# A change to a kernel

A Trainium2 kernel in raw Bass. Each change is traced through the code before it is run; then its result is given, and at the end why.

## The inputs

From the reference program:

~~~python
kernel_name = 'mk_audio_tower_d2_tok_audfeat768_r4_2b9d48'
~~~

The reference program's inputs, by name, type and shape:

~~~text
x: float32 [64, 256, 192]
L0_tok_w: float32 [192, 192]
L0_attn_time_decay: float32 [192]
L0_attn_time_first: float32 [192]
L0_attn_time_mix_k: float32 [1, 1, 192]
L0_attn_time_mix_v: float32 [1, 1, 192]
L0_attn_time_mix_r: float32 [1, 1, 192]
L0_attn_Wk: float32 [192, 192]
L0_attn_Wv: float32 [192, 192]
L0_attn_Wr: float32 [192, 192]
L0_attn_Wo: float32 [192, 192]
L0_ffn_in_weight: float32 [768, 192]
L0_ffn_in_bias: float32 [768]
L0_ffn_out_weight: float32 [768, 192]
L1_attn_Wq: float32 [192, 192]
L1_attn_Wk: float32 [192, 192]
L1_attn_bk: float32 [192]
L1_attn_Wv: float32 [192, 192]
L1_attn_bv: float32 [192]
L1_attn_gq: float32 [192]
L1_attn_gk: float32 [192]
L1_attn_Wo: float32 [192, 192]
L1_attn_bo: float32 [192]
L1_ffn_router_w: float32 [8, 192]
L1_ffn_w1: float32 [8, 192, 768]
L1_ffn_b1: float32 [8, 768]
L1_ffn_w2: float32 [8, 768, 192]
L1_ffn_b2: float32 [8, 192]
~~~

## The kernel

This version passes the check below. Parts that the changes do not touch are left out, as marked.

~~~python
from contextlib import ExitStack
import concourse.bass as bass
from concourse import mybir
ALU = mybir.AluOpType
ACT = mybir.ActivationFunctionType
AX = mybir.AxisListType
F32 = mybir.dt.float32
F32R = mybir.dt.float32r
BF16 = mybir.dt.bfloat16
U32 = mybir.dt.uint32
I32 = mybir.dt.int32
P = 128
# ... lines 13 to 17 left out
        self.engine, self.sem, self.per_round = engine, sem, per_round
# ... lines 19 to 28 left out
def build_tower(nc, a, out):
    NB, T2, C = a["x"].shape
    T = T2 // 2
    F = a["L0_ffn_upT"].shape[1]
    E = a["L1_ffn_routerT"].shape[1]
    HEADS, HD = 12, C // 12
    KC, CL = 2, C - P
    G = 4
    NG = NB // G
    N = G * T
    SEG, M = G + G // 2, N + N // 2
    SIDES = ((slice(0, G), slice(0, N)), (slice(G, SEG), slice(N, M)))
    FM = F // P
    HJ, HC = 4, HEADS // 4
    ET = 512
    ES = ET // P
    REGION = NB * T + ET
    NF, EH = NB * T * 2 // ET, ET // 2
    NT = NF + E - 1
    MAXT = NB * T // ET
    HB, LB = 2, 4
    CH = 128
    INFO = 8
    ROW = INFO + C + CL
    assert T == P and N == 512 and 2 * CL == P and NT > 2 * LB
    rows_in = nc.dram_tensor("expert_rows_in", (E * REGION + ET, ROW), F32).ap()
    total = out.rearrange("b p c -> (b p) c")
    b1_columns = nc.dram_tensor("b1_columns", (E * P, FM), F32).ap()
    with ExitStack() as ctx:
        def sb(name, shape, dt=F32):
            return ctx.enter_context(nc.sbuf_tensor(name, shape, dt))
        ps = ctx.enter_context(nc.psum_tensor("ps", [P, 8, 512], F32))
# ... lines 61 to 69 left out
        before = sg("before", [P, P], BF16)
# ... lines 71 to 88 left out
        b_up = sg("b_up", [P, FM])
        w_down = sg("w_down", [P, FM, C])
# ... lines 91 to 160 left out
        hid = sg("hid", [P, FM, N])
# ... lines 162 to 186 left out
        mth = buf[0][:, 0:E * MAXT].rearrange("p (e m) -> p e m", m=MAXT)
        tile_i = sg("tile_i", [P, NT], I32)
        pair_i = sg("pair_i", [P, E // 2, 2], I32)
        odd_i = sg("odd_i", [P, E // 2, 2], I32)
        over = buf[1][:, 0:E * MAXT].rearrange("p (e m) -> p e m", m=MAXT)
        over_half = buf[2][:, 0:E * MAXT].rearrange("p (e m) -> p e m", m=MAXT)
        n_less = sg("n_less", [P, E])
        units = sg("units", [P, 2 * E])
        unit_end = sg("unit_end", [P, 2 * E])
        unit = sg("unit", [P, NT])
        place_in = sg("place_in", [P, NT])
        extra = sg("extra", [P, 1])
        extra2 = sg("extra2", [P, 1])
        nth_half = sg("nth_half", [P, E - 1])
        pair = sg("pair", [P, E])
        odd = sg("odd", [P, E])
        is_split = sg("is_split", [P, E - 1])
        is_half = sg("is_half", [P, NT])
        base_f = sg("base_f", [P, NT])
        b1_rows = hid[0:E * FM, 0, 0:P]
        b1_cols = hid[:, 1, 0:E * FM]
        n_tiles = sg("n_tiles", [P, E])
        one_row = sg("one_row", [P, 2 * E])
        passed = hid[:, 0:2, :].rearrange("p m n -> p (m n)")[:, 0:NT * 2 * E].rearrange("p (n e) -> p n e", e=2 * E)
        its = hid[:, 2, 0:NT * E].rearrange("p (n e) -> p n e", e=E)
        exp_f = sg("exp_f", [P, NT])
        off_f = sg("off_f", [P, NT])
        ok_f = sg("ok_f", [P, NT])
        towers.close()
        def ring(depth, name, shape, dt=F32):
            return [sb(f"{name}{b}", shape, dt) for b in range(depth)]
        w1_raw = ring(HB, "w1_raw", [P, 2, F])
        w2_raw = ring(HB, "w2_raw", [P, FM, C])
        eb1 = ring(LB, "eb1", [P, FM])
        eb2 = ring(LB, "eb2", [P, C])
        w1_hi = ring(HB, "w1_hi", [P, 2, F], F32R)
# ... lines 223 to 229 stand in the diff
        ey = ring(HB, "ey", [P, ES, C])
        ex = ring(LB, "ex", [P, ES, ROW])
        etoken = ring(LB, "etoken", [P, ES], U32)
        eweight = ring(LB, "eweight", [P, ES])
        first_is = ring(LB, "first_is", [P, ES])
        names = """tok_in weights_in passed gaps_zeroed ident_ready pool_consts dve_consts
            x_loaded x_diffed dT_psum dT_ready tok_psum tanh_ready
            a_stats a_rstd a_hn a_hT_psum a_hT xr_ready xk_ready xv_ready r_psum k_psum v_psum
            tanh_r_ready k_ready v_ready
            keep_arg keep_ready take_arg take_ready z_ready zexp_ready sy_ready
            oproj_psum h_kept hB_ready
            b_stats b_rstd b_hn b_hT_psum b_hT b_low up_high up_split up_psum hid_ready down_psum hC_ready
            c_stats c_rstd c_hn c_hT_psum c_hT
            res_ready qkv_psum qkv_out qk_stats qk_rstd q_norm k_norm kT_psum kT_ready qT_psum qT_ready
            scores_psum max_ready exp_ready vpad_ready oT_psum oT_ready aproj_psum hF_ready h_stored
            r_stats r_rstd r_hn r_hT_psum r_hT r_twice
# ... lines 246 to 252 stand in the diff
        S = {n: ctx.enter_context(nc.semaphore(n)) for n in names}
        e_w1 = [ctx.enter_context(nc.semaphore(f"e_w1_{b}")) for b in range(HB)]
        e_w2 = [ctx.enter_context(nc.semaphore(f"e_w2_{b}")) for b in range(HB)]
        e_bias = [ctx.enter_context(nc.semaphore(f"e_bias{b}")) for b in range(LB)]
        N_LOADS, SP_LOADS = 42, 33
        W1_LOADS, BIAS_LOADS = 3, 2
        e_rows_in = [ctx.enter_context(nc.semaphore(f"e_rows_in{b}")) for b in range(LB)]
        block = ctx.enter_context(nc.Block())
        def stand_alone(engine):
            engine.sem_inc(S["passed"], 1)
        def filling(g):
            return isinstance(g, int) and g < 3
        def fill_round(i):
            return isinstance(i, int) and 0 <= i < 3
        def after_fill(i):
            return isinstance(i, int) and i == 3
        def wkv_banks(g):
            if not filling(g):
                return dict(r=0, k=0, v=0)
            return dict(r=4, k=0, v=6) if g < 2 else dict(r=6, k=0, v=0)
        def queries_bank(t):
            return ps[:, 7 if t == 0 else 3, 0:HC * P]
        def stages(i):
            if isinstance(i, int):
                return [i - n if 0 <= i - n < NG else None for n in range(-1, 5)]
            return [i - n for n in range(-1, 5)]
        def rounds(engine, round_):
            for i in range(-1, 5):
                round_(i)
            with engine.Fori(5, NG - 1) as i:
                round_(i)
            for i in range(NG - 1, NG + 4):
                round_(i)
        def expert_steps(engine, step, first):
            for j in range(first, LB):
                step((j // LB, j % LB))
# ... lines 289 to 294 left out
        def shift(t, d):
            i, u = t
            i, u = i + (u + d) // LB, (u + d) % LB
            if isinstance(i, int) and not 0 <= LB * i + u < NT:
                return None
            return (i, u)
        def number(t):
            return LB * t[0] + t[1]
        def uses(t):
            return (LB // HB) * t[0] + t[1] // HB + 1
        def at_least(t, n):
            return not isinstance(t[0], int) or number(t) >= n
        def subtiles(t):
            return ES if not isinstance(t[0], int) or number(t) < NF else ES // 2
        def rows_of(t):
            return subtiles(t) * P
        def added(t, d):
            j = number(t) + d + 1
# ... lines 313 to 315 left out
        def chunked(w, ap):
            return [(w[:, 0], ap[0:P]), (w[:, 1], ap[CL:C])]
        def paired(w, ap):
            return [(w[:, 0], ap[0:P]), (w[0:CL, 1], ap[P:C]), (w[CL:P, 1], ap[P:C])]
# ... lines 320 to 324 left out
        def _(sp):
# ... lines 326 to 337 left out
            half = C // 2
            loads += [
                (chan[0:half, :, 0], a["L0_chan"][:, :, 0]),
                (chan[half:P, :, 0], a["L0_chan"][0:P - half, :, 1]),
                (chan[0:CL, :, 1], a["L0_chan"][P - half:half, :, 1]),
                (chan[CL:P, :, 1], a["L0_chan"][P - half:half, :, 1]),
# ... lines 344 to 359 left out
            for n, name in enumerate(("L1_attn_gq", "L1_attn_gk")):
# ... lines 361 to 394 left out
            sp.dma_start(rows_in[E * REGION:E * REGION + ET, :].rearrange("(p s) c -> p s c", s=ES),
                         pad_tile).then_inc(S["pads_stored"], 16)
            sp.wait_ge(S["pads_ready"], 1)
            for e in range(E):
                at = sp.value_load(pad_row[0:1, e:e + 1], min_val=e * REGION, max_val=(e + 1) * REGION - 2 * ET)
                for half in range(2):
                    sp.dma_start(rows_in[bass.ds(at + half * ET, ET), :].rearrange("(p s) c -> p s c", s=ES),
# ... lines 402 to 406 left out
            def load_rows(t):
                j, u = number(t), t[1]
                if at_least(t, LB):
                    sp.wait_ge(S["e_picked"], j - LB + 1)
                    sp.wait_ge(S["e_xT_psum"], j - LB + 1)
# ... lines 412 to 415 left out
            def load_weights(t):
                j, u, b = number(t), t[1], t[1] % HB
                e = sp.value_load(tile_exp[0:1, bass.ds(j, 1)], min_val=0, max_val=E - 1)
                w1 = a["L1_ffn_w1"]
                if at_least(t, HB):
                    sp.wait_ge(S["w_low"], j - HB + 1)
                sp.dma_start(w1_raw[b][:, 0, :], w1[bass.ds(e * C, CH), :]).then_inc(e_w1[b], 16)
                for half in range(2):
                    sp.dma_start(w1_raw[b][half * CL:(half + 1) * CL, 1, :],
                                 w1[bass.ds(e * C + CH, CL), :]).then_inc(e_w1[b], 16)
                if at_least(t, LB):
# ... lines 427 to 430 left out
                if at_least(t, HB):
                    sp.wait_ge(S["w2_split"], j - HB + 1)
# ... lines 433 to 435 left out
            def e_step(t):
                if shift(t, 0):
                    if not at_least(t, 1):
# ... lines 439 to 448 left out
        def _(pe):
            def transposes(src, bank):
                for t in range(G):
                    for k in range(KC):
                        last = nc.tensor.transpose(ps[:, bank + k, t * T:(t + 1) * T],
                                                   src[:, t, k * CL:k * CL + P], ident[:, :])
                return last
            def rest(n):
                return slice(CL * (1 - n), CL * (1 - n) + CL)
# ... lines 458 to 475 left out
            def side(n):
                return slice(CL * n, CL * n + CL)
            def channels_out(bank, w, w_diag, rhs):
                out, half = compact(bank), N // 2
                for n in range(2):
                    nc.tensor.matmul(out[:, n * half:(n + 1) * half], w[:, 0, 0:P], rhs[:, n * half:(n + 1) * half],
                                     start=True, stop=False)
                for n in range(2):
                    nc.tensor.matmul(out[side(n), N:M], w[:, 0, P:C], rhs[:, n * half:(n + 1) * half],
                                     start=False, stop=False)
                for n in range(2):
                    nc.tensor.matmul(out[:, n * half:(n + 1) * half], w[side(n), 1, 0:P], rhs[side(n), N:M],
# ... lines 488 to 515 left out
            def expert_biases():
                pe.wait_ge(S["b1_in"], 16)
                nc.tensor.transpose(ps[0:P, 7, 0:E * FM], b1_rows,
                                    ident[0:E * FM, 0:E * FM]).then_inc(S["b1_psum"], 1)
# ... lines 520 to 563 left out
            def b_mlp_up(g, m):
# ... lines 565 to 567 left out
                if m >= 2:
                    pe.wait_ge(S["hid_ready"], FM * g + m - 1)
                terms = ((up_hi, hTB), (up_hi, hTB_lo), (up_lo, hTB))
                for n, (w, x) in enumerate(terms):
                    nc.tensor.matmul(ps[:, 2 + m % 2, :], w[:, m % 2, m * P:(m + 1) * P], x[:, m % 2, :],
                                     start=(n == 0), stop=False)
                if m % 2:
                    for n, (w, x) in enumerate(terms):
# ... lines 576 to 580 left out
            def b_mlp_down(g, ts):
                pe.wait_ge(S["hid_ready"], FM * g + FM)
                for t in ts:
                    for m in range(FM):
                        last = nc.tensor.matmul(ps[:, 2 + t // 2, (t % 2) * C:(t % 2 + 1) * C],
                                                hid[:, m, t * T:(t + 1) * T], w_down[:, m, :],
                                                start=(m == 0), stop=(m == FM - 1))
                if t == G - 1:
                    last.then_inc(S["down_psum"], 1)
            def c_qkv(g, ts):
                pe.wait_ge(S["c_hT"], g + 1)
                half = C + C // 2
                def o(t, n):
                    return ps[:, 4 + 2 * (t % 2) + n, 0:half]
                for t in ts:
# ... lines 596 to 604 left out
                    nc.tensor.matmul(o(t, 0)[:, C:half], ones_bf[:, :], b_qkv[:, 0:C // 2], start=False, stop=False)
# ... lines 606 to 639 left out
            def c_scores(g, t, half):
                if half == 0:
# ... lines 642 to 644 left out
                else:
                    pe.wait_ge(S["exp_ready"], 2 * (G * g + t - 1) + half + 1)
                for c in range(HC):
                    for j in (2 * half, 2 * half + 1):
                        rows, heads = slice(32 * j, 32 * j + 32), slice(c * P, (c + 1) * P)
# ... lines 650 to 667 left out
            def c_project(g, t):
# ... lines 669 to 673 left out
                for c, rows in enumerate((P, C - P + 1)):
# ... lines 675 to 677 left out
            def r_logits(g):
                pe.wait_ge(S["r_hT"], g + 1)
                for k, rows in enumerate((slice(0, P), rest(0))):
# ... lines 681 to 698 left out
            def fill(gn, ga, gb, gc):
# ... lines 700 to 712 left out
                if gb is not None:
                    for m in range(2, FM):
# ... lines 715 to 759 left out
                if gb is not None: b_mlp_up(gb, 3)
                if gr is not None: r_places(gr)
                if gb is not None: b_mlp_up(gb, 4)
                if gb is not None: b_mlp_up(gb, 5)
                if gc is not None: c_keys(gc, gr)
                if gb is not None: b_mlp_down(gb, (0,))
                if gb is not None: b_mlp_down(gb, (1,))
                if gc is not None: c_queries(gc, 0)
                if gb is not None: b_mlp_down(gb, (2,))
                if gc is not None: c_scores(gc, 0, 0)
                if gc is not None: c_scores(gc, 0, 1)
                if gb is not None: b_mlp_down(gb, (3,))
                if ga is not None: a_project(ga, gn)
                if gc is not None: c_queries(gc, 1, gb)
                if gc is not None: c_scores(gc, 1, 0)
                if gn is not None: a_hidden(gn)
                if gc is not None: c_scores(gc, 1, 1)
                if gc is not None: c_queries(gc, 2, gb)
                if gc is not None: c_values(gc, 0, gb)
                if gc is not None: c_scores(gc, 2, 0)
                if gn is not None and not filling(gn): a_r(gn)
                if gc is not None: c_scores(gc, 2, 1)
            rounds(pe, round_)
            pe.wait_ge(S["slots_ready"], NG)
            counts(NG)
            def e_transposes(t):
                j, u = number(t), t[1]
                pe.wait_ge(e_rows_in[u], (t[0] + 1) * 16)
                if at_least(t, 1):
                    pe.wait_ge(S["x_low"], j)
                    pe.wait_ge(S["e_hid"], FM * (j - 1) + 4)
                for s in range(subtiles(t)):
                    for k in range(2):
                        last = nc.tensor.transpose(ps[:, 2 + k, s * P:(s + 1) * P],
                                                   ex[u][:, s, INFO + k * CH:INFO + (k + 1) * CH], ident[:, :])
                last.then_inc(S["e_xT_psum"], 1)
            def e_up(t):
                j, b, n_rows = number(t), t[1] % HB, rows_of(t)
                pe.wait_ge(S["x_low"], j + 1)
                pe.wait_ge(S["w_high"], j + 1)
# ... lines 800 to 815 stand in the diff
                pe.wait_ge(S["e_hid_low"], FM * j + FM)
                pe.wait_ge(S["w2_split"], j + 1)
                if at_least(t, 1):
                    pe.wait_ge(S["e_y"], j)
                for s in range(subtiles(t)):
                    q = slice(s * P, (s + 1) * P)
                    for m in range(FM):
                        nc.tensor.matmul(ps[:, 4 + s, 0:2 * C], h_hi[b][:, m, q], w2_hl[b][:, m, :],
                                         start=(m == 0), stop=False)
                        last = nc.tensor.matmul(ps[:, 4 + s, 0:C], h_lo[b][:, m, q], w2_hl[b][:, m, 0:C],
                                                start=False, stop=(m == FM - 1))
                last.then_inc(S["e_down_psum"], 1)
            def e_step(t):
                if shift(t, 1):
                    e_up(shift(t, 1))
                if shift(t, 2):
                    e_transposes(shift(t, 2))
                if shift(t, 0):
                    e_down(t)
            expert_steps(pe, e_step, -2)
        @block.scalar
        def _(act):
            def two(bank, rows, cols):
                return ps[0:rows, bank:bank + 2, 0:cols]
            def normalise(dst, src, scale, bias, ts):
                for n, t in enumerate(ts):
                    last = nc.scalar.activation(dst(n), src(n), ACT.Identity, bias=bias[:, t:t + 1],
                                                scale=scale[:, t:t + 1])
                return last
            def ln_out(g, name, dst, src, scale, bias):
                act.wait_ge(S[f"{name}_rstd"], g + 1)
                normalise(lambda t: dst[:, t, :], lambda t: src[:, t, :], scale, bias,
                          range(G)).then_inc(S[f"{name}_hn"], 1)
            def a_out(g):
                act.wait_ge(S["a_rstd"], g + 1)
                normalise(lambda t: hnA[:, t * T:(t + 1) * T], lambda t: hA[:, t, 0:P], rstdA, shiftA, range(G))
                normalise(lambda t: hnA[:, N + t % 2 * T + t // 2 * CL:N + t % 2 * T + (t // 2 + 1) * CL],
# ... lines 853 to 874 left out
            def a_delta(g):
                act.wait_ge(S["dT_psum"], g + 1)
                nc.scalar.activation(dT.rearrange("p (k n) -> p k n", k=KC), two(0, P, N),
                                     ACT.Copy).then_inc(S["dT_ready"], 1)
# ... lines 879 to 882 left out
            def expert_biases():
                act.wait_ge(S["b1_psum"], 1)
                nc.scalar.activation(b1_cols, ps[0:P, 7, 0:E * FM], ACT.Copy).then_inc(S["b1_ready"], 1)
                act.wait_ge(S["b1_ready"], 1)
                act.dma_start(b1_columns.rearrange("(e p) m -> p e m", p=P),
                              b1_cols.rearrange("p (e m) -> p e m", m=FM)).then_inc(S["b1_stored"], 16)
            def a_hidden(g):
                act.wait_ge(S["a_hT_psum"], g + 1)
                nc.scalar.activation(hTA[:, :, 1:T + 1], compact(0).rearrange("p (s t) -> p s t", t=T),
                                     ACT.Copy).then_inc(S["a_hT"], 1)
# ... lines 893 to 895 left out
            def a_kv(g, name, dst):
# ... lines 897 to 901 left out
                nc.scalar.activation(dst[:, :], compact(wkv_banks(g)[name]), ACT.Copy).then_inc(S[f"{name}_ready"], 1)
# ... lines 903 to 911 left out
            def transposed(g, name, dst, bank):
                act.wait_ge(S[f"{name}_hT_psum"], g + 1)
                nc.scalar.activation(dst[:, :, :], two(bank, P, N), ACT.Copy).then_inc(S[f"{name}_hT"], 1)
            def b_gelu(g, m):
                if isinstance(g, int) and g == 0 and m == 0:
                    act.wait_ge(S["b1_stored"], 16)
                act.wait_ge(S["up_psum"], FM * g + m + 1)
                nc.scalar.activation(hid[:, m, :], ps[:, 2 + m % 2, :], ACT.Gelu,
                                     bias=b_up[:, m:m + 1]).then_inc(S["hid_ready"], 1)
            def c_qkv(g, t):
# ... lines 922 to 925 left out
                nc.scalar.activation(qk[:, t, :, :], two(bank, P, C), ACT.Copy)
                nc.scalar.activation(v_s[:, t, :].rearrange("p (two c) -> p two c", two=2),
                                     ps[:, bank:bank + 2, C:C + C // 2], ACT.Copy).then_inc(S["qkv_out"], 1)
            def c_queries(g, t):
                act.wait_ge(S["qT_psum"], G * g + t + 1)
                nc.scalar.activation(qT[:, t % 2, :], queries_bank(t), ACT.Copy).then_inc(S["qT_ready"], 1)
            def c_exps(g, t, half):
                act.wait_ge(S["max_ready"], 2 * (G * g + t) + half + 1)
                for j in (2 * half, 2 * half + 1):
# ... lines 935 to 939 left out
            def c_values(g, t):
                act.wait_ge(S["oT_psum"], G * g + t + 1)
                nc.scalar.activation(oT[:, t % 2, 0, :], ps[:, 2, 0:P], ACT.Copy)
                nc.scalar.activation(oT[0:C - P, t % 2, 1, :], ps[0:C - P, 2, P:2 * P],
                                     ACT.Copy).then_inc(S["oT_ready"], 1)
            def r_twice(g):
                act.wait_ge(S["r_hn"], g + 1)
                nc.scalar.activation(hnR_twice, hnR[:, :, CH:C], ACT.Copy).then_inc(S["r_twice"], 1)
# ... lines 948 to 1008 left out
                if gr is not None: c_values(gr, 2)
                if gc is not None: transposed(gc, "c", hTC, 4)
                if ga is not None: a_kv(ga, "v", v_c)
                if ga is not None: a_take_exp(ga)
                if ga is not None: a_keep_exp(ga)
                if gc is not None: c_qkv(gc, 0)
                if gc is not None: c_qkv(gc, 1)
                if gr is not None: c_values(gr, 3)
                if gb is not None: ln_out(gb, "b", hnB, hB, rstdB, shiftB)
                if gn is not None: a_delta(gn)
                if gc is not None: c_qkv(gc, 2)
                if gc is not None: c_qkv(gc, 3)
                if ga is not None: a_z_exp(ga)
                if gb is not None: transposed(gb, "b", hTB, 2)
                if gr is not None: r_out(gr)
                if gr is not None: transposed(gr, "r", hTC, 4)
                if gb is not None: b_gelu(gb, 0)
                if gb is not None: b_gelu(gb, 1)
                if gr is not None: r_twice(gr)
                if gc is not None: c_k_norm(gc)
                if gb is not None: b_gelu(gb, 2)
                if gb is not None: b_gelu(gb, 3)
            loads = [
                *chunked(up_raw, a["L0_ffn_upT"]),
                (b_up[:, :], a["L0_ffn_bias"]),
                (w_down[:, :, :], a["L0_ffn_out_weight"].rearrange("(m p) n -> p m n", p=P)),
                (w_ao[:, 0, :], a["L1_attn_WoT"][0:P, :]),
                (w_ao[0:C - P, 1, :], a["L1_attn_WoT"][P:C, :]),
                (w_ao[C - P:C - P + 1, 1, :], row(a["L1_attn_bo"])),
                *chunked(w_router, a["L1_ffn_routerT"]),
            ]
            for dst, src in loads:
                act.dma_start(dst, src).then_inc(S["weights_in"], 16)
            assert len(loads) == N_LOADS - SP_LOADS, len(loads)
            rounds(act, round_)
            def e_weights(t):
                b = t[1] % HB
# ... lines 1046 to 1052 stand in the diff
                if at_least(t, HB):
                    act.wait_ge(S["e_up_psum"], FM * (number(t) - HB + 1))
                nc.scalar.activation(x_hl[b][:, :, 0:rows_of(t)], ps[:, 2:4, 0:rows_of(t)],
                                     ACT.Copy).then_inc(S["x_high"], 1)
            def e_gelu(t):
                j, u, b, n = number(t), t[1], t[1] % HB, rows_of(t)
                for m in range(FM):
                    act.wait_ge(S["e_up_psum"], FM * j + m + 1)
                    if m == 0:
                        act.wait_ge(e_bias[u], (t[0] + 1) * 16 * BIAS_LOADS)
                        if at_least(t, HB):
                            act.wait_ge(S["e_down_psum"], j - HB + 1)
                    if at_least(t, 1):
                        act.wait_ge(S["e_hid_low"], FM * (j - 1) + m + 1)
                    nc.scalar.activation(h_full[:, m, 0:n], ps[:, m % 4, 0:n], ACT.Gelu, bias=eb1[u][:, m:m + 1])
                    nc.scalar.activation(h_hi[b][:, m, 0:n], ps[:, m % 4, 0:n], ACT.Gelu,
                                         bias=eb1[u][:, m:m + 1]).then_inc(S["e_hid"], 1)
            def e_step(t):
                if shift(t, 2):
                    e_weights(shift(t, 2))
                if shift(t, 1):
                    e_gelu(shift(t, 1))
                if shift(t, 2):
                    e_rows(shift(t, 2))
            expert_steps(act, e_step, -2)
        @block.gpsimd
        def _(pool):
            init = Chain(pool, S["p_init"], 13)
            init.begin(0)
            init.link(nc.gpsimd.memset(ident[:, :], 0.0))
            init.link(nc.gpsimd.affine_select(out=ident[:, :], in_=ident[:, :], compare_op=ALU.not_equal, fill=1.0,
                                              base=0, pattern=[[-1, P]], channel_multiplier=1))
            pool.sem_inc(S["ident_ready"], 1)
            nc.gpsimd.memset(gam[:, :, :], 0.0).then_inc(S["gaps_zeroed"], 1)
            pool.wait_ge(S["gaps_zeroed"], 1)
            init.link(nc.gpsimd.memset(ones_bf[:, :], 1.0))
            init.link(nc.gpsimd.affine_select(out=before[:, :], in_=ones_bf[:, :], compare_op=ALU.is_gt, fill=0.0,
                                              base=0, pattern=[[1, P]], channel_multiplier=-1))
            init.link(nc.gpsimd.memset(neg_half[:, :], -0.5))
            init.link(nc.gpsimd.iota(lane8_i[:, :, :], [[0, G], [1, E]], base=0, channel_multiplier=0))
            init.link(nc.gpsimd.iota(region_i[:, :, :], [[0, G], [REGION, E]], base=0, channel_multiplier=0))
            init.link(nc.gpsimd.iota(pad_token[:, :], [[1, ES]], base=NB * T, channel_multiplier=ES))
            init.link(nc.gpsimd.iota(token_i[:, :], [[T, G]], base=0, channel_multiplier=1))
            init.link(nc.gpsimd.iota(mth_i[:, :, :], [[0, E], [ET, MAXT]], base=0, channel_multiplier=0))
            init.link(nc.gpsimd.iota(tile_i[:, :], [[1, NT]], base=0, channel_multiplier=0))
            init.link(nc.gpsimd.iota(pair_i[:, :, :], [[1, E // 2], [0, 2]], base=NF, channel_multiplier=0))
            init.link(nc.gpsimd.iota(odd_i[:, :, :], [[0, E // 2], [EH, 2]], base=0, channel_multiplier=0))
            init.end()
            pool.sem_inc(S["pool_consts"], 1)
            count = Chain(pool, S["p_count"], 2)
            tokens = Chain(pool, S["p_tok"], 2)
            def rstd(g, name, out_, shift_, mv, n):
                chain = Chain(pool, S[f"p_{name}"], 2)
                chain.begin(g)
                pool.wait_ge(S[f"{name}_stats"], g + 1)
                stand_alone(pool)
                nc.gpsimd.tensor_scalar(shift_, mv[:, :, 0], -1.0, None, ALU.mult)
                chain.link(nc.gpsimd.tensor_scalar(out_, mv[:, :, 1], EPS, None, ALU.add))
                chain.link(nc.gpsimd.tensor_tensor(out_, out_, neg_half[:, 0:n], ALU.pow))
                chain.end()
                last = nc.gpsimd.tensor_tensor(shift_, shift_, out_, ALU.mult)
                if name == "c":
                    last = nc.gpsimd.tensor_scalar(twiceC[:, :], out_, 1.0, None, ALU.add)
                last.then_inc(S[f"{name}_rstd"], 1)
# ... lines 1117 to 1127 left out
            def r_tokens(g):
                tokens.begin(g)
                if isinstance(g, int) and g == 0:
                    pool.wait_ge(S["weights_in"], 16 * N_LOADS)
                    pool.wait_ge(S["dve_consts"], 1)
                if not isinstance(g, int) or g > 0:
                    pool.wait_ge(S["scattered"], 16 * 2 * G * g)
                    stand_alone(pool)
                tokens.link(nc.gpsimd.tensor_copy(rowR[:, :, 4], token_f[:, :]), stand_alone)
                tokens.link(nc.gpsimd.tensor_scalar(token_f[:, :], token_f[:, :], float(N), None, ALU.add))
                tokens.end()
            def r_scatter(g):
                pool.wait_ge(S["slots_ready"], g + 1)
                pool.wait_ge(S["r_twice"], g + 1)
                if isinstance(g, int) and g == NG - 1:
                    pool.wait_ge(S["pads_stored"], 16 * (2 * E + 1))
                stand_alone(pool)
                for s in range(2):
                    for t in range(G):
                        n = s * G + t
                        nc.gpsimd.indirect_dma_start(
                            rows_in, bass.IndirectOffsetOnAxis(ap=slot_i[:, n:n + 1], axis=0),
                            rowR[:, t, :], None).then_inc(S["scattered"], 16)
            def round_(i):
                _, ga, _, gc, gr, gs = stages(i)
                if gc is not None: rstd(gc, "b", rstdB[:, :], shiftB[:, :], mvB, G)
                if gs is not None: rstd(gs, "r", rstdR[:, :], shiftR[:, :], mvR, G)
                if gs is not None: r_tokens(gs)
                if gr is not None: rstd(gr, "qk", rstd_qk[:, :], shift_qk[:, :], mv_qk, 2 * G)
                if ga is not None: rstd(ga, "a", rstdA[:, :], shiftA[:, :], mvA, G)
                if gs is not None: r_count(gs)
                if gc is not None: rstd(gc, "c", rstdC[:, :], shiftC[:, :], mvC, G)
                if gs is not None: r_scatter(gs)
            rounds(pool, round_)
            def e_weights(t):
                b = t[1] % HB
# ... lines 1164 to 1170 stand in the diff
                pool.wait_ge(S["e_y"], j + 1)
                if at_least(t, 1):
                    pool.wait_ge(S["e_added"], added(t, -1))
                stand_alone(pool)
                for s in range(subtiles(t)):
                    nc.gpsimd.indirect_dma_start(
                        total, bass.IndirectOffsetOnAxis(ap=etoken[u][:, s:s + 1], axis=0),
                        ey[b][:, s, :], None, bounds_check=NB * T - 1, oob_is_err=False,
                        compute_op=ALU.add).then_inc(S["e_added"], 16)
            def e_step(t):
                if shift(t, 2):
                    e_weights(shift(t, 2))
                if shift(t, -1):
                    e_add(shift(t, -1))
            pool.wait_ge(S["pads_stored"], 16 * (2 * E + 1))
            expert_steps(pool, e_step, -2)
        @block.vector
        def _(dve):
            init = Chain(dve, S["d_init"], 9)
            def zeros():
                init.begin(0)
                nc.vector.memset(hTA[:, :, 0:1], 0.0)
                nc.vector.memset(o_s[:, 0:1], 0.0)
                nc.vector.memset(p_s[:, 0:1], 0.0)
                nc.vector.memset(q_s[:, 0:1], 0.0)
                nc.vector.memset(run_bf[:, :], 0.0)
                nc.vector.memset(rowR[:, :, :], 0.0)
                nc.vector.memset(oT[C - P:C - P + 1, :, 1, :], 1.0)
                nc.vector.memset(qpad[:, :, :, :], 0.0)
                nc.vector.memset(kpad[:, :, :, :], 0.0)
                nc.vector.memset(vpad[:, :, :, :], 0.0)
                for w_diag in (w_r_diag, w_k_diag, w_v_diag):
                    nc.vector.memset(w_diag[:, :], 0.0)
                nc.vector.memset(one_row[:, :], 1.0)
                init.link(nc.vector.memset(no_token[:, :], 0.0))
            def constants():
                dve.wait_ge(S["weights_in"], 16 * N_LOADS)
                dve.wait_ge(S["pool_consts"], 1)
                for k, (segs, _) in enumerate(SIDES):
# ... lines 1210 to 1213 left out
                for w, w_diag in ((w_r, w_r_diag), (w_k, w_k_diag), (w_v, w_v_diag)):
                    for n in range(2):
                        rows = slice(CL * n, CL * n + CL)
# ... lines 1217 to 1247 left out
            def a_delta(g):
                dve.wait_ge(S["x_loaded"], 16 * (g + 1))
                nc.vector.tensor_tensor(delta, xt[:, :, 0:C], xt[:, :, C:2 * C],
                                        ALU.subtract).then_inc(S["x_diffed"], 1)
# ... lines 1252 to 1262 left out
            def a_mix(g):
                dve.wait_ge(S["a_hT"], g + 1)
                tok.begin(g, 3)
                tok.link(nc.vector.tensor_tensor(diff, hTA[:, :, 1:T + 1], hTA[:, :, 0:T], ALU.subtract))
                tok.end()
                mixes = ((4, xr, "xr_ready"), (2, xk, "xk_ready"), (3, xv, "xv_ready"))
                for mix, dst, name in (mixes[1], mixes[0], mixes[2]) if filling(g) else mixes:
                    for k, (segs, cols) in enumerate(SIDES):
# ... lines 1271 to 1275 left out
            def a_exponents(g):
# ... lines 1277 to 1282 left out
                for k, (segs, cols) in enumerate(SIDES):
                    nc.vector.scalar_tensor_tensor(
# ... lines 1285 to 1288 left out
                        ALU.add, ALU.subtract)
                nc.vector.memset(keep[:, :, 0:1], 0.0).then_inc(S["keep_arg"], 1)
                nc.vector.tensor_tensor(take, k_s[:, :], o_s[:, 1:M + 1], ALU.subtract).then_inc(S["take_arg"], 1)
            def a_fraction_args(g):
                wkv.begin(g, 1)
                for k, (_, cols) in enumerate(SIDES):
                    last = nc.vector.scalar_tensor_tensor(z_s[:, cols], k_s[:, cols], chan[:, 1, k:k + 1],
                                                          o_s[:, cols], ALU.add, ALU.subtract)
# ... lines 1297 to 1359 left out
            def up_halves():
# ... lines 1361 to 1363 left out
                nc.vector.tensor_tensor(up_lo[:, :, :], up_raw, up_hi[:, :, :].bitcast(F32),
                                        ALU.subtract).then_inc(S["up_split"], 1)
            def b_low(g):
                dve.wait_ge(S["b_hT"], g + 1)
                nc.vector.tensor_tensor(hTB_lo[:, :, :], ps[:, 2:4, :], hTB[:, :, :].bitcast(F32),
                                        ALU.subtract).then_inc(S["b_low"], 1)
# ... lines 1370 to 1375 left out
            def c_max(g, t, half):
                dve.wait_ge(S["scores_psum"], 2 * (G * g + t) + half + 1)
                nc.vector.tensor_reduce(nmax[:, t, 2 * half:2 * half + 2, :],
                                        ps[:, 4 + 2 * half:6 + 2 * half, 0:HC * P]
# ... lines 1380 to 1422 left out
            def r_pick(g):
# ... lines 1424 to 1435 left out
                nc.vector.tensor_tensor(gap[:, :], top8[:, :, 1], top8[:, :, 0],
                                        ALU.subtract).then_inc(S["gap_ready"], 1)
# ... lines 1438 to 1550 left out
            link(nc.vector.tensor_tensor(units[:, E:2 * E], n_tiles[:, :], units[:, 0:E], ALU.subtract))
# ... lines 1552 to 1554 left out
            late = slice(NF, NT)
            link(nc.vector.tensor_tensor(is_split[:, :], nth_half[:, :], extra2[:, :].to_broadcast([P, E - 1]),
                                         ALU.is_lt))
            link(nc.vector.tensor_tensor(unit[:, late], unit[:, late], extra[:, :].to_broadcast([P, E - 1]),
                                         ALU.subtract))
            link(nc.vector.tensor_tensor(pair[:, 0:E - 1], pair[:, 0:E - 1], unit[:, late], ALU.subtract))
# ... lines 1561 to 1570 left out
            nc.vector.tensor_tensor(off_f[:, :], unit[:, :], off_f[:, :], ALU.subtract)
            link(nc.vector.tensor_tensor(exp_f[:, :], exp_f[:, :], is_half[:, :], ALU.subtract))
            link(nc.vector.tensor_tensor(its[:, :, :], per(exp_f[:, :], 0, [P, NT, E]),
                                         per(lane8[:, 0, :], 1, [P, NT, E]), ALU.is_equal))
            link(nc.vector.tensor_tensor(its[:, :, :], its[:, :, :], per(units[:, 0:E], 1, [P, NT, E]), ALU.mult))
            link(nc.vector.tensor_reduce(base_f[:, :], its[:, :, :], AX.X, ALU.add))
            link(nc.vector.scalar_tensor_tensor(base_f[:, :], base_f[:, :], float(ET) / E, is_half[:, :],
                                                ALU.mult, ALU.mult))
            nc.vector.tensor_scalar(ok_f[:, :], exp_f[:, :], float(E), None, ALU.is_lt)
            link(nc.vector.scalar_tensor_tensor(off_f[:, :], off_f[:, :], float(ET), place_in[:, :],
                                                ALU.mult, ALU.add))
            link(nc.vector.tensor_tensor(off_f[:, :], off_f[:, :], ok_f[:, :], ALU.mult))
            nc.vector.tensor_scalar(expert_of[:, :], exp_f[:, :], float(E - 1), None, ALU.min)
            link(nc.vector.scalar_tensor_tensor(off_f[:, :], exp_f[:, :], float(REGION), off_f[:, :],
                                                ALU.mult, ALU.add))
            nc.vector.tensor_copy(tile_exp[:, :], expert_of[0:1, :])
            link(nc.vector.tensor_tensor(off_f[:, :], off_f[:, :], base_f[:, :], ALU.add))
            link(nc.vector.tensor_copy(tile_row[:, :], off_f[0:1, :]))
            dve.sem_inc(S["table_ready"], 1)
            dve.wait_ge(S["scattered"], 16 * 2 * G * NG)
            dve.wait_ge(S["h_stored"], 16 * NG)
            table.end()
            exp_chain = Chain(dve, S["d_exp"], 4)
            w2_chain = Chain(dve, S["d_w2"], 1)
            def e_weights(t):
                b = t[1] % HB
                w2_chain.begin(number(t))
                dve.wait_ge(e_w2[b], uses(t) * 16)
                if at_least(t, HB):
                    dve.wait_ge(S["e_down_psum"], number(t) - HB + 1)
                w2_chain.link(nc.vector.tensor_copy(w2_hl[b][:, :, 0:C], w2_raw[b][:, :, :]))
                w2_chain.end()
                nc.vector.tensor_tensor(w2_hl[b][:, :, C:2 * C], w2_raw[b][:, :, :], w2_hl[b][:, :, 0:C].bitcast(F32),
                                        ALU.subtract).then_inc(S["w2_split"], 1)
            def e_low(t):
                j, b, n = number(t), t[1] % HB, rows_of(t)
                for m in range(FM):
                    dve.wait_ge(S["e_hid"], FM * j + m + 1)
                    nc.vector.tensor_tensor(h_lo[b][:, m, 0:n], h_full[:, m, 0:n], h_hi[b][:, m, 0:n].bitcast(F32),
                                            ALU.subtract).then_inc(S["e_hid_low"], 1)
# ... lines 1611 to 1619 stand in the diff
                dve.wait_ge(e_rows_in[u], (t[0] + 1) * 16)
                if at_least(t, LB):
                    dve.wait_ge(S["e_added"], added(t, -LB))
                exp_chain.link(nc.vector.tensor_tensor(first_is[u][:, 0:n], ex[u][:, 0:n, 2],
                                                       expert_of[:, bass.ds(j, 1)].to_broadcast([P, n]),
                                                       ALU.is_equal))
                nc.vector.tensor_tensor(etoken[u][:, 0:n], ex[u][:, 0:n, 4], no_token[:, 0:n], ALU.add)
                exp_chain.link(nc.vector.tensor_tensor(first_is[u][:, 0:n], first_is[u][:, 0:n], ex[u][:, 0:n, 0],
                                                       ALU.mult))
                nc.vector.tensor_tensor(eweight[u][:, 0:n], first_is[u][:, 0:n], ex[u][:, 0:n, 1],
                                        ALU.add).then_inc(S["e_picked"], 1)
            def e_result(t):
                u, b, n = t[1], t[1] % HB, subtiles(t)
                dve.wait_ge(S["e_down_psum"], number(t) + 1)
                dve.wait_ge(e_bias[u], (t[0] + 1) * 16 * BIAS_LOADS)
                if at_least(t, HB):
                    dve.wait_ge(S["e_added"], added(t, -HB))
                dve.wait_ge(S["e_picked"], number(t) + 1)
                exp_chain.link(nc.vector.tensor_tensor(
                    ey[b][:, 0:n, :], ps[:, 4:4 + n, 0:C],
                    eb2[u][:, :].rearrange("p (o c) -> p o c", o=1).to_broadcast([P, n, C]), ALU.add))
                exp_chain.link(nc.vector.tensor_tensor(ey[b][:, 0:n, :], ps[:, 4:4 + n, C:2 * C], ey[b][:, 0:n, :],
                                                       ALU.add))
                exp_chain.end()
                nc.vector.tensor_tensor(ey[b][:, 0:n, :], ey[b][:, 0:n, :],
                                        eweight[u][:, 0:n].rearrange("p (s o) -> p s o", o=1)
                                        .to_broadcast([P, n, C]), ALU.mult).then_inc(S["e_y"], 1)
            def e_step(t):
                if shift(t, 1):
                    e_low(shift(t, 1))
                if shift(t, 2):
                    e_rows(shift(t, 2))
                if shift(t, 1):
                    e_weights(shift(t, 1))
                if shift(t, 0):
                    e_pick(t)
                    e_result(t)
# ... lines 1657 to 1696 left out
~~~

## The check

Each version is built for the chip and then run in the instruction-level simulator with its race detector on. The run must end, and the outputs must be finite and agree with the reference within bounds. A version can fail by a data race, a semaphore race, a deadlock, NaN or inf, wrong values, a read of memory that it has not written, or a refusal by the build. The simulator fills memory that was never written with NaN and refuses most reads of bytes that still belong to an earlier tile.

## Change 1, to the kernel above

~~~diff
--- before.py
+++ after.py
@@ -223,7 +223,7 @@
         w1_lo = ring(HB, "w1_lo", [P, 2, F], F32R)
         w2_hl = ring(HB, "w2_hl", [P, FM, 2 * C], F32R)
         x_hl = ring(HB, "x_hl", [P, 2, ET], F32R)
-        x_lo = ring(HB, "x_lo", [P, ET], F32R)
+        x_lo = ring(HB, "x_lo", [P, 2, ET], F32R)
         h_full = sb("h_full", [P, FM, ET])
         h_hi = ring(HB, "h_hi", [P, FM, ET], F32R)
         h_lo = ring(HB, "h_lo", [P, FM, ET], F32R)
@@ -246,7 +246,7 @@
             logits_psum picked_ready base_ready tokens_ready place_psum gap_ready egap_ready slots_ready scattered
             counts_psum pad_tile_ready pads_ready pads_stored table_ready
             b1_in b1_psum b1_ready b1_stored
-            w_high w_low w2_split e_xT_psum x_high x_low e_up_psum e_hid e_hid_low e_down_psum
+            w_high w_low w_low_first w2_split e_xT_psum x_high x_low e_up_psum e_hid e_hid_low e_down_psum
             e_picked e_y e_added
             d_wkv d_tok d_b d_c d_r d_qk d_v d_route d_init d_table d_exp d_w2
             p_a p_b p_c p_r p_qk p_count p_tok p_init""".split()
@@ -800,16 +800,23 @@
                 pe.wait_ge(S["w_low"], j + 1)
                 if at_least(t, 1):
                     pe.wait_ge(S["e_hid"], FM * j)
-                for m in range(FM):
-                    if m >= 4:
-                        pe.wait_ge(S["e_hid"], FM * j + m - 3)
-                    f = slice(m * P, (m + 1) * P)
-                    x0, x1, x_rest = (x_hl[b][:, 0, 0:n_rows], x_hl[b][:, 1, 0:n_rows], x_lo[b][:, 0:n_rows])
-                    terms = [(w1_hi[b][:, 0, f], x0), (w1_hi[b][:, 1, f], x1), (w1_hi[b][:, 0, f], x_rest),
-                             (w1_lo[b][:, 0, f], x0), (w1_lo[b][:, 1, f], x1)]
-                    for n, (w, x) in enumerate(terms):
-                        last = nc.tensor.matmul(ps[:, m % 4, 0:n_rows], w, x, start=(n == 0), stop=(n == len(terms) - 1))
-                    last.then_inc(S["e_up_psum"], 1)
+                def up(m):
+                    return ps[:, m % 4, 0:n_rows]
+                for ms in (range(4), range(4, FM)):
+                    for m in ms:
+                        if m >= 4:
+                            pe.wait_ge(S["e_hid"], FM * j + m - 3)
+                        half = slice(CL * (m % 2), CL * (m % 2) + CL)
+                        nc.tensor.matmul(up(m), w1_hi[b][half, 1, m * P:(m + 1) * P], x_lo[b][half, 1, 0:n_rows],
+                                         start=True, stop=False)
+                    for m in ms:
+                        f = slice(m * P, (m + 1) * P)
+                        x0, x1, x_rest = (x_hl[b][:, 0, 0:n_rows], x_hl[b][:, 1, 0:n_rows], x_lo[b][:, 0, 0:n_rows])
+                        terms = [(w1_hi[b][:, 0, f], x0), (w1_hi[b][:, 0, f], x_rest),
+                                 (w1_lo[b][:, 0, f], x0), (w1_lo[b][:, 1, f], x1)]
+                        for n, (w, x) in enumerate(terms):
+                            last = nc.tensor.matmul(up(m), w, x, start=False, stop=(n == len(terms) - 1))
+                        last.then_inc(S["e_up_psum"], 1)
             def e_down(t):
                 j, b = number(t), t[1] % HB
                 pe.wait_ge(S["e_hid"], FM * j + FM)
@@ -1046,7 +1053,8 @@
                 act.wait_ge(e_w1[b], uses(t) * 16 * W1_LOADS)
                 if at_least(t, HB):
                     act.wait_ge(S["e_up_psum"], FM * (number(t) - HB + 1))
-                nc.scalar.activation(w1_hi[b][:, :, :], w1_raw[b][:, :, :], ACT.Copy).then_inc(S["w_high"], 1)
+                nc.scalar.activation(w1_hi[b][:, :, :], w1_raw[b][:, :, :], ACT.Copy)
+                nc.scalar.activation(w1_lo[b][0:CL, 1, :], w1_raw[b][0:CL, 1, :], ACT.Copy).then_inc(S["w_high"], 1)
             def e_rows(t):
                 b = t[1] % HB
                 act.wait_ge(S["e_xT_psum"], number(t) + 1)
@@ -1164,7 +1172,12 @@
                 pool.wait_ge(S["w_high"], number(t) + 1)
                 if at_least(t, HB):
                     pool.wait_ge(S["e_up_psum"], FM * (number(t) - HB + 1))
-                nc.gpsimd.tensor_tensor(w1_lo[b][:, :, :], w1_raw[b][:, :, :], w1_hi[b][:, :, :].bitcast(F32),
+                if at_least(t, 1):
+                    pool.wait_ge(S["w_low"], number(t))
+                nc.gpsimd.tensor_tensor(w1_lo[b][:, 0, :], w1_raw[b][:, 0, :], w1_hi[b][:, 0, :].bitcast(F32),
+                                        ALU.subtract).then_inc(S["w_low_first"], 1)
+                pool.wait_ge(S["w_low_first"], number(t) + 1)
+                nc.gpsimd.tensor_tensor(w1_lo[b][CL:P, 1, :], w1_raw[b][CL:P, 1, :], w1_hi[b][CL:P, 1, :].bitcast(F32),
                                         ALU.subtract).then_inc(S["w_low"], 1)
             def e_add(t):
                 j, u, b = number(t), t[1], t[1] % HB
@@ -1611,9 +1624,8 @@
             def e_rows(t):
                 b, n = t[1] % HB, rows_of(t)
                 dve.wait_ge(S["x_high"], number(t) + 1)
-                nc.vector.tensor_tensor(x_lo[b][:, 0:n], ps[:, 2, 0:n], x_hl[b][:, 0, 0:n].bitcast(F32), ALU.subtract)
-                nc.vector.tensor_tensor(x_hl[b][CL:P, 1, 0:n], ps[CL:P, 3, 0:n], x_hl[b][CL:P, 1, 0:n].bitcast(F32),
-                                        ALU.subtract).then_inc(S["x_low"], 1)
+                nc.vector.tensor_tensor(x_lo[b][:, :, 0:n], ps[:, 2:4, 0:n],
+                                        x_hl[b][:, :, 0:n].bitcast(F32), ALU.subtract).then_inc(S["x_low"], 1)
             def e_pick(t):
                 j, u, n = number(t), t[1], subtiles(t)
                 exp_chain.begin(j)
~~~

### Trace

1. The hunks in order.
- Hunk 1: `x_lo` grows from [P, ET] to [P, 2, ET], F32R.
- Hunk 2: new semaphore `w_low_first`.
- Hunk 3: `e_up` runs m in two groups. Each m opens bank `m % 4` with a 64-row matmul, `w1_hi[b][half, 1]` by `x_lo[b][half, 1]`. Four terms follow, and `(w1_hi[:, 1], x1)` is removed.
- Hunk 4: ScalarE also copies `w1_raw[b][0:CL, 1]` into `w1_lo[b][0:CL, 1]`. `w_high` moves to that copy.
- Hunk 5: the GpSimd subtraction splits into chunk 0 (increments `w_low_first`) and `[CL:P, 1]` (increments `w_low`), with two new waits.
- Hunk 6: one VectorE subtraction fills both chunks of `x_lo` from banks 2 and 3. The in-place write to `x_hl[CL:P, 1]` is removed.

2. Sizes and layout. `2 * CL == P` gives CL = 64 and C = 192. `b_mlp_up(gb, 5)` is the highest m called, so FM = 6 and the groups are m = 0..3 and m = 4..5.
- `load_weights` puts rows `e * C + CH` onward (64 rows) into both partition halves of `w1_raw[:, 1]`. Call them W.
- `ROW = INFO + C + CL`, with `r_twice` copying `hnR[:, :, CH:C]`, points to channels 128..191 (X) appearing twice in bank 3. The view behind `hnR_twice` is left out; the old in-place split relies on the same doubling.

3. Is the sum still right?
- Before: `x1` = [Xhi; Xlo]. `w1_hi[:, 1]` = [Whi; Whi] gave Whi·Xhi + Whi·Xlo, and `w1_lo[:, 1]` gave Wlo·Xhi + Wlo·Xlo.
- After: `x1` = [Xhi; Xhi] and `x_lo[:, 1]` = [Xlo; Xlo]. The opening matmul over one half gives Whi·Xlo, for either half.
- `w1_lo[:, 1]` is now [Whi from the ScalarE copy; Wlo from GpSimd]. Against `x1` it gives Whi·Xhi + Wlo·Xhi.
- Only Wlo·Xlo is lost, a product of two rounding remainders. Chunk 0 never had that term. The arithmetic holds.

4. Who writes the new bytes?
- `x_lo[b][:, :, 0:n]` is written whole before `x_low` rises, and `e_up` waits `x_low >= j + 1`. For half tiles n = 256, and reader and writer both use `rows_of(t)`.
- `w1_lo[:, 0]` and `w1_lo[CL:P, 1]` come from GpSimd, and `w1_lo[0:CL, 1]` from ScalarE. Together they cover the tile, and the two engines' parts are disjoint. Every byte read has a writer.

5. Accumulation flags. For m = 0..3 the `start=True` matmuls open banks 0, 1, 2 and 3, one group per bank, each on all 128 partitions. The four later terms per bank use `start=False` and add. In the second group, m = 4 reopens bank 0 after `e_hid >= 6j + 1`, and m = 5 reopens bank 1 after `e_hid >= 6j + 2`. No bank holds two open groups.

6. Row tiles. Even m uses partitions 0..63 and odd m uses 64..127, so these are different row tiles.
- The Trainium skill, "PSUM — Partial Sum Buffer", warns that different row tiles may not write one bank at the same time. The half matmuls of a group go to distinct banks (0..3, then 0 and 1), so none of them collide with each other.
- Question: does the full-array matmul for m = 4 on bank 0 conflict with the half matmul on bank 0, two instructions earlier? It uses all 128 rows, including those of the half tile, so its row groups are not disjoint from it. The Trainium skill, "TensorE: Matmul & The Clock Gate", states that matmuls start and end in program order.
- Both operands of each half matmul take the same `half`, starting at 0 or 64, as tile positions require. The Trainium skill does not say whether F32R limits row tiling, which leaves a small risk at the build.

7. Earlier writes to banks 2 and 3. All four banks are now opened at once.
- Banks 2 and 3 held the transposes of tile j, read by ScalarE (`x_high`) and then VectorE. The single VectorE instruction reads both banks and carries `x_low`, so `x_low >= j + 1` covers both readers.
- `e_hid >= FM * j` covers every Gelu read of tile j − 1. For j = 0 no Gelu precedes; for j = 5 the value is 30.
- The next transposes, tile j + 1, wait `e_hid >= 6j + 4`, which means banks 2 and 3 have been read. These waits are unchanged and sufficient.

8. Deadlock in group two? m = 5 waits `e_hid >= 6j + 2` before the terms of m = 4 issue. That needs `e_up_psum >= 6j + 2`, already issued in group one. Gelu's wait `e_hid_low >= 6(j − 1) + m + 1` belongs to the previous tile. `e_up_psum` still rises six times per tile in m order. No cycle forms.

9. Overwriting `x_lo[b]` (write after read). Its readers are `e_up` of tile j − 2. ScalarE `e_rows` waits `e_up_psum >= FM * (j − 1)` before `x_high`, and VectorE waits `x_high >= j + 1`. For j = 2 that value is 6, the last matmul of tile 0, and it follows that tile's half matmuls in order. The chain closes it.

10. ScalarE's added copy.
- It stands behind `e_w1[b]` and `e_up_psum >= FM * (j − 1)`, which releases the previous reads of `w1_lo[b]`.
- `w_high` now sits on the second copy, while GpSimd and TensorE read `w1_hi` from the first. The PSUM page lists the ScalarE queue as strict FIFO. The kernel's `c_qkv` and `e_gelu` signal two outputs with one trailing increment on that basis.
- The two copies write different tensors and neither reads the other.
- GpSimd's read of `w1_hi[b]` for tile j − 2 is released through `e_up`, which waited `w_low`.
- The reload of `w1_raw[b]` waits `w_low >= j − 1`. That increment follows `w_high` and, through `w_low_first`, the first subtraction. All readers are covered.

11. GpSimd semaphores.
- Tile 0: no `w_low` wait. The first operation raises `w_low_first` to 1, the wait for 1 passes, and the second raises `w_low` to 1.
- Tile 1: waits `w_low >= 1`, then `w_low_first` reaches 2 and `w_low` reaches 2.
- Tile j: `w_low >= j`, then `w_low_first >= j + 1`, through the last tile NT − 1.
- Each semaphore has one incrementing instruction, and each increment is ordered before the next by these waits, so every wait is met by one definite increment.
- The explicit wait also handles the eight Q7 cores not acting as a barrier between instructions: `w_low` implies that chunk 0 has landed.
- Four waits now precede the first subtraction without `stand_alone`. Its purpose is not printed; it precedes a compute instruction in `rstd` and indirect DMAs in `r_scatter` and `e_add`. The waits themselves are separate instructions.
- The second subtraction has SBUF operands only, all starting at partition 64, which is legal.

12. VectorE operand and space. The subtraction has one PSUM input across two banks and one SBUF input, the form of `b_low`. The growth is 2 KiB per slot, 4 KiB per partition. The printed ring shapes give about 150 KiB after `towers.close()`. The persistent tensors are left out, so no total can be formed, but the margin to 208 KiB looks wide. One more semaphore stays under the 256 on the core, of which some are reserved.

13. Weighing. No printed line leads to a fault. The riskiest new access is the opening write into banks 2 and 3 at the start of `e_up`, closed by `pe.wait_ge(S["x_low"], j + 1)` and `pe.wait_ge(S["e_hid"], FM * j)`. What remains is the half-row matmul sharing a bank with later full matmuls, and the legality of 64-row F32R operands. The forecast is a pass.

Verdict before the run: it passes the check (chance of passing: 77 in 100).

### Result

The version failed with a data race.

~~~text
RaceCondition: Serialization hazard (Pool instruction with Q7 core 0 reading SBUF partitions 64-79 then Pool instruction with Q7 core 4 reading SBUF partitions 64-79): the earlier instruction is Pool instruction #571 and engine Pool is only synchronized with Pool instructions through #570 when the current instruction issues; two Q7 cores both reading, or both writing, the same 16 SBUF partitions at the same time can corrupt data and hang the Pool engine (seen on trn2 hardware). Make the Pool engine wait for the earlier instruction's completion before it issues the current one.
Earlier instruction:
I-8713 :  PL TensorTensor wait:S[w_low_first]>=4 out=[dt.float32r@w1_lo1_set+99072:[[1536, 64], [1, 768]]] in=[dt.float32@w1_raw1_set+99072:[[1536, 64], [1, 768]], dt.float32@w1_hi1_set+99072:[[1536, 64], [1, 768]]] op=AluOpType.subtract  update:S[w_low]++1
Current instruction:
I-8718 :  PL DMACopy out=[dt.float32@out_0_set:[[192, 8192], [1, 192]]] in=[dt.float32@ey0_set:[[768, 128], [1, 192]], dt.uint32@etoken0_set:[[4, 128], [1, 1]], R[Pool_val_8191_8716]] queue=qPoolDynamic mode=Copy oob_is_err=False cce_op=AluOpType.add single_packet=False ant_dge_precooked=False  update:S[e_added]+=16
~~~

## Trying a fix

The message pairs the second Pool subtraction (#571, `w_low_first>=4`, so tile 3) with the first accumulating DMA of `e_add` for tile 0 in the same step. The change starts that subtraction at partition 64. Q7 cores count from the operand's start, so core 0 reads partitions 64-79, whereas the DMA's 128-partition operands give them to core 4. The wait on `w_low_first` covers the first subtraction, #570; the split's wait for `w_low` comes only in the next `e_weights`, after `e_add`. The repair tried here makes Pool see `w_low >= number(t) + 1` before any later Pool instruction. Moving the wait to the end of `e_weights` serves both `e_add` and the next tile, needing no special count for the last steps. No other printed Pool operand starts off partition 0.

~~~diff
--- before.py
+++ after.py
@@ -1173,6 +1173,4 @@
                 if at_least(t, HB):
                     pool.wait_ge(S["e_up_psum"], FM * (number(t) - HB + 1))
-                if at_least(t, 1):
-                    pool.wait_ge(S["w_low"], number(t))
                 nc.gpsimd.tensor_tensor(w1_lo[b][:, 0, :], w1_raw[b][:, 0, :], w1_hi[b][:, 0, :].bitcast(F32),
                                         ALU.subtract).then_inc(S["w_low_first"], 1)
@@ -1180,4 +1178,5 @@
                 nc.gpsimd.tensor_tensor(w1_lo[b][CL:P, 1, :], w1_raw[b][CL:P, 1, :], w1_hi[b][CL:P, 1, :].bitcast(F32),
                                         ALU.subtract).then_inc(S["w_low"], 1)
+                pool.wait_ge(S["w_low"], number(t) + 1)
             def e_add(t):
                 j, u, b = number(t), t[1], t[1] % HB
~~~

Each tile raises `w_low` once, so `number(t) + 1` is met by the subtraction just issued, and no cycle can form. `e_add` then starts after core 0 has finished partitions 64-79. In the reverse direction, the next full-partition subtraction keeps the DMA's core mapping, and its `w_low_first` wait should cover the earlier DMA instructions before cores shift. Whether the detector accepts that indirect cover is the main risk; later loop tiles are also not yet proven. Chance of passing: 85 in 100.

The patched version failed with a data race.

~~~text
RaceCondition: Serialization hazard (Pool instruction with Q7 core 4 reading SBUF partitions 64-79 then Pool instruction with Q7 core 0 reading SBUF partitions 64-79): the earlier instruction completes at semaphore $211 >= 64 and engine Pool has only waited for $211 >= 0 when the current instruction issues; two Q7 cores both reading, or both writing, the same 16 SBUF partitions at the same time can corrupt data and hang the Pool engine (seen on trn2 hardware). Make the Pool engine wait for the earlier instruction's completion before it issues the current one.
Earlier instruction:
[cut]
~~~

### A second try, on top of the first

The first fault is gone, and its reverse, which it hid, now shows: the first patch fell short. A Pool instruction that completes at `$211 >= 64` precedes a core-0 read of partitions 64-79. The text is cut after the header. Sixteen times four subtiles is 64, which fits `e_added` after tile 0, and the current instruction is then likely tile 4's second subtraction. Pool has waited for 0: `w_low_first` shows only that the full subtraction ended, not the indirect DMA. At `e_weights` for tile w the latest `e_add` issued is tile w − 4, because one step uses shifts 2 and −1. The half subtraction needs `added(t, -LB)`, the count that `e_pick` awaits for the same distance, guarded by `at_least(t, LB)`. No other printed Pool operation changes cores.

~~~diff
--- before.py
+++ after.py
@@ -1175,4 +1175,6 @@
                 nc.gpsimd.tensor_tensor(w1_lo[b][:, 0, :], w1_raw[b][:, 0, :], w1_hi[b][:, 0, :].bitcast(F32),
                                         ALU.subtract).then_inc(S["w_low_first"], 1)
+                if at_least(t, LB):
+                    pool.wait_ge(S["e_added"], added(t, -LB))
                 pool.wait_ge(S["w_low_first"], number(t) + 1)
                 nc.gpsimd.tensor_tensor(w1_lo[b][CL:P, 1, :], w1_raw[b][CL:P, 1, :], w1_hi[b][CL:P, 1, :].bitcast(F32),
~~~

The half subtraction now starts only after every DMA issued before it has completed, and the wait on `w_low` still guards the DMAs after it. Those DMAs are already issued, so the new wait cannot form a cycle. Tiles 0 to 3 have no earlier `e_add`. The left-out body of `added` is used elsewhere with the same arguments. Remaining risks are waits crowding before one Pool instruction, and hazards in tiles that no run has reached. Chance of passing: 86 in 100.

The patched version passed the check.

The runs confirm both directions in the simulator; the patched version was not run on a chip. The patch cures the fault and keeps the change. It gives up overlap: each `e_add` starts after the newest `[CL:P]` subtraction, and from tile 4 on that subtraction waits for the adds of tile w − 4. The body of `added` is left out, so its count rests on its use in `e_pick`. The second try's "every DMA issued before it" is shown only for the `e_add` DMAs: no printed Pool line waits for the last group's `r_scatter` DMAs before tile 0's half subtraction, so what orders those rests on left-out lines and on the passing run. The first forecast's "should cover the earlier DMA instructions" proved false.

## Why change 1 failed

The deciding rule comes from the messages: two Q7 cores must not both read, or both write, the same 16 partitions at once. The Trainium skill, "GPSIMD Engine Reference", says consecutive Pool instructions are no barrier between cores. An indirect DMA needs its own completion count, since a later compute instruction's completion does not stand in for it. Before the change the unwaited sequence was harmless, as the 128-partition subtraction likely kept each core on its own 16. By the messages, a trn2 chip can corrupt data or hang.

The trace in hindsight. Step 11 went wrong. It closed the new instruction with "The second subtraction has SBUF operands only, all starting at partition 64, which is legal" and checked the cores only between the two subtractions: "The explicit wait also handles the eight Q7 cores". No step visited the indirect DMAs on either side: `e_add` later in the same Pool `e_step`, and the `e_add` of the step before. The step never asked which cores serve a slice starting at partition 64.

Step 11 also miscounted: "Four waits now precede the first subtraction" is three (`w_high`, `e_up_psum`, `w_low`). Step 12's "about 150 KiB" adds up to about 165 KiB, which leaves about 43 KiB of the 208 KiB before the persistent tensors, so "the margin to 208 KiB looks wide" was not shown. Step 13's "No printed line leads to a fault" falls with step 11, and its riskiest access, "the opening write into banks 2 and 3", is not where the runs failed. Its fallback risks, the half-row matmuls and F32R, remain in the patched version, which passed.

To carry over. When a change adds a GpSimd instruction or moves its start partition, work out which Q7 core serves each 16 partitions, there and in the Pool instructions before and after it, indirect DMAs included. Where two different cores would both read, or both write, the same 16, the later instruction must wait until the earlier one has completed. For an earlier DMA, the wait must show that the DMA's own completion count was reached. An unwaited neighbour that was safe beside a 128-partition instruction may reach the same partitions from another Q7 core.
